# Degree-scaled graph aggregation, residual normalization, then top-two expert feed-forward

A Trainium2 kernel in raw Bass, and a series of changes to it. Each change is traced through the code, then its result is given.

The kernel first normalizes the rows of `x`, counts the degree of each source node with one-hot matmuls, and writes scaled rows to `y_tab`. Pool then gathers `y_tab` rows for groups of up to 896 edges into `ring`, VectorE builds one-hot matrices of the destinations, TensorE sums the rows through them into `ps_g`, and VectorE adds the sums into `acc`. A `flag` computed on the chip chooses between a fast path with a 64-wide window per group and a general path that walks 250-wide windows over all nodes. Blocks of 250 nodes then pass through the graph weights, a leaky maximum, a norm, a residual, a second normalization, and eight experts with a top-two mask. The engines are ordered by explicit semaphores, with `steps` chaining dependent VectorE instructions.

## The inputs

The reference program's inputs, by name, type and shape:

~~~text
x: float32 [6250, 256]
src: int32 [200000]
dst: int32 [200000]
L0_gnn_W1: float32 [256, 256]
L0_gnn_W2: float32 [256, 256]
L0_gnn_b: float32 [256]
L0_ffn_Wg: float32 [256, 8]
L0_ffn_bg: float32 [8]
L0_ffn_W1: float32 [8, 256, 512]
L0_ffn_b1: float32 [8, 512]
L0_ffn_W2: float32 [8, 512, 256]
L0_ffn_b2: float32 [8, 256]
~~~

## The kernel

This version passes the check below. Parts that the changes do not touch are left out, as marked.

~~~python
from contextlib import ExitStack
import concourse.bass as bass
from concourse import mybir
F32 = mybir.dt.float32
BF16 = mybir.dt.bfloat16
I32 = mybir.dt.int32
U32 = mybir.dt.uint32
ALU = mybir.AluOpType
ACT = mybir.ActivationFunctionType
AX = mybir.AxisListType
P = 128
EPS = 1e-5
TPG = 7
GE = TPG * P
GPI = 9
RING = 3
WIN = 64
NB = 250
SUB = 125
LEAD = 2
HC_COLS = 32
def steps(eng, sem, base):
    at = [0]
    def link(ins, after=None):
        at[0] += 1
        ins.then_inc(sem, 1)
        eng.wait_ge(sem, base + at[0])
        if after:
            after(eng)
    link.at = at
    return link
def bass_gnn_ffn(nc, x, src, dst, gw1, gw2, gb, wg, bg, w1, b1, w2, b2, out):
    N, D = x.shape
    NE = src.shape[0]
    E, _, H = w1.shape
    KC = D // P
    HCH = H // P
    NBLK = N // NB
    FULL = NE // GE
    NG = FULL + 1
    SHORT_TILES = 2
    SHORT = (NE - FULL * GE) // SHORT_TILES
    LASTJ = (NG - 1) // GPI
    LASTK = (NG - 1) % GPI
    ACCW = N + WIN
    RT = N // SUB
    XC = 5
    TC = RT // XC
    HCOL = NE // SUB
    LO = 64
    HI = -(-N // LO)
    MG = NG // 2
    assert NBLK * NB == N and NG % 2 == 0 and KC == 2 and SHORT * SHORT_TILES + FULL * GE == NE and SHORT <= P
    assert LASTJ == NBLK - 1 and HCOL % (2 * HC_COLS) == 0 and RT * SUB == N
    y_tab = nc.dram_tensor("y_tab", (N, D), F32, kind="Internal").ap()
    xn_tab = nc.dram_tensor("xn_tab", (N, D), F32, kind="Internal").ap()
    deg_tab = nc.dram_tensor("deg_tab", (HI * LO,), F32, kind="Internal").ap()
    r_tab = nc.dram_tensor("r_tab", (N,), F32, kind="Internal").ap()
    min_tab = nc.dram_tensor("min_tab", (NG,), I32, kind="Internal").ap()
    max_tab = nc.dram_tensor("max_tab", (NG,), I32, kind="Internal").ap()
    with ExitStack() as ctx:
        def sb(name, shape, dt=F32):
            return ctx.enter_context(nc.sbuf_tensor(name, shape, dt))
        def psum(name, shape):
            return ctx.enter_context(nc.psum_tensor(name, shape, F32))
        def sem(name):
            return ctx.enter_context(nc.semaphore(name))
# ... lines 68 to 75 left out
        idx_s = sb("idx_s", [SHORT, SHORT_TILES], U32)
        dst_s = sb("dst_s", [SHORT, SHORT_TILES], I32)
        loc = sb("loc", [P, RING, TPG])
        oh = sb("oh", [P, RING, TPG, WIN])
        gw_sb = sb("gw_sb", [P, 2, KC, D])
        gb_b = sb("gb_b", [SUB, D])
        wg_sb = sb("wg_sb", [P, KC, E])
        bg_b = sb("bg_b", [SUB, E])
        b1_sb = sb("b1_sb", [P, E, HCH])
        b2_sb = sb("b2_sb", [E, D])
        x_blk = sb("x_blk", [SUB, 2, D])
        xn_blk = sb("xn_blk", [SUB, 2, D])
        r_blk = sb("r_blk", [P, NB])
        rs = sb("rs", [P, KC, NB])
        u_t = sb("u_t", [P, KC, NB])
        v_t = sb("v_t", [P, KC, NB])
        emb = sb("emb", [SUB, 2, D])
        junk = sb("junk", [SUB, 2, D], BF16)
        x1 = sb("x1", [SUB, 2, D])
        xn2T = sb("xn2T", [P, KC, NB])
        gelu = sb("gelu", [P, 2, HCH, NB])
        accy = sb("accy", [SUB, 2, D])
        outb = sb("outb", [SUB, 2, D])
        ssq = sb("ssq", [SUB, 2])
        rn = sb("rn", [SUB, 2])
        stats = sb("stats", [SUB, 2, 6])
        mv = sb("mv", [SUB, 2, 2])
        rstd2 = sb("rstd2", [SUB, 2])
        score = sb("score", [SUB, 2, E])
        top = sb("top", [SUB, 2, 8])
        topi = sb("topi", [SUB, 2, 8], U32)
        topf = sb("topf", [SUB, 2, 8])
        mask = sb("mask", [SUB, 2, E])
        maskT = sb("maskT", [E, 2, SUB])
        ident = sb("ident", [P, P])
        iota_w = sb("iota_w", [P, WIN])
        iota_8 = sb("iota_8", [SUB, E])
        iota_nb = sb("iota_nb", [P, NB])
# ... lines 114 to 117 left out
        base_f = sb("base_f", [P, NG])
        flag_f = sb("flag_f", [1, 2])
        flag = sb("flag", [1, 1], I32)
        xbuf = wts[0:SUB, 0:RT * D].rearrange("p (t d) -> p t d", d=D)
        hi_b = wts[0:SUB, RT * D:RT * D + HCOL // 2].bitcast(BF16)
        lo_b = wts[0:SUB, RT * D + HCOL // 2:RT * D + HCOL].bitcast(BF16)
        rows0 = ring[:, 0:1, :, :].rearrange("p a t d -> p (a t) d")
        base_bi = rows0[:, 0, 0:NG].bitcast(I32)
        max_i = rows0[0:1, 1, 0:NG].bitcast(I32)
        thr = rows0[0:1, 2, :]
        span = rows0[0:1, 3, 0:NG]
        late = rows0[0:1, 4, 0:NG]
        a0 = 0
        def part(n):
            nonlocal a0
            a0 += n
            return acc[:, a0 - n:a0]
        src_i = part(HCOL)[0:SUB].bitcast(U32)
        hi_i = part(HCOL)[0:SUB].bitcast(U32)
        lo_i = part(HCOL)[0:SUB].bitcast(U32)
        iota_v = part(HI * HC_COLS // 2)[0:SUB].bitcast(BF16).rearrange("p (v c) -> p v c", c=HC_COLS)
        oh_hi = part(HI * HC_COLS)[0:SUB].bitcast(BF16).rearrange("p (b v c) -> p b v c", b=2, c=HC_COLS)
        oh_lo = part(LO * HC_COLS)[0:SUB].bitcast(BF16).rearrange("p (b v c) -> p b v c", b=2, c=HC_COLS)
        junk_t = part(TC * D // 2)[0:SUB].bitcast(BF16).rearrange("p (t d) -> p t d", d=D)
        dst_g = part(2 * GE)[0:MG].bitcast(I32).rearrange("p (s e) -> p s e", s=2)
        gmin = sb("gmin", [MG, 2], I32)
        gmax = sb("gmax", [MG, 2], I32)
        deg_hl = sb("deg_hl", [HI, LO])
        deg = rows0[0:SUB, 5, 0 * RT:1 * RT]
        r_col = rows0[0:SUB, 5, 1 * RT:2 * RT]
        negmean = rows0[0:SUB, 5, 2 * RT:3 * RT]
        rowsum = rows0[0:SUB, 5, 3 * RT:4 * RT]
        rowsq = rows0[0:SUB, 5, 4 * RT:5 * RT]
        std = rows0[0:SUB, 6, 0 * RT:1 * RT]
        rstd = rows0[0:SUB, 6, 1 * RT:2 * RT]
        nmr = rows0[0:SUB, 6, 2 * RT:3 * RT]
        eps_t = sb("eps_t", [SUB, 1])
        ps_g = psum("ps_g", [P, RING, 512])
        ps_h = psum("ps_h", [P, 2, 512])
        ps_y = psum("ps_y", [P, 2, 512])
        ps_a = psum("ps_a", [P, 512])
# ... lines 159 to 175 left out
        flag_chain = sem("flag_chain")
        flag_ready = sem("flag_ready")
        deg_done = sem("deg_done")
        deg_out = sem("deg_out")
# ... lines 180 to 182 left out
        r_out = sem("r_out")
        ln_sum = sem("ln_sum")
        ln_neg = sem("ln_neg")
        ln_sq = sem("ln_sq")
        ln_std = sem("ln_std")
        ln_scale = sem("ln_scale")
# ... lines 189 to 206 left out
        emb_ready = sem("emb_ready")
        ssq_ready = sem("ssq_ready")
        ssq_floor = sem("ssq_floor")
        norm_ready = sem("norm_ready")
        var_ready = sem("var_ready")
        std2_ready = sem("std2_ready")
        x1_done = sem("x1_done")
        xn2_ready = sem("xn2_ready")
        xn2T_done = sem("xn2T_done")
        xn2T_ready = sem("xn2T_ready")
        gate_done = sem("gate_done")
        gate_chain = sem("gate_chain")
        mask_ready = sem("mask_ready")
        maskT_done = sem("maskT_done")
        maskT_ready = sem("maskT_ready")
        b2_done = sem("b2_done")
        init_done = sem("init_done")
        hid_ready = sem("hid_ready")
        gelu_done = sem("gelu_done")
        y_ready = sem("y_ready")
        y_added = sem("y_added")
        stored = sem("stored")
        waited = sem("waited")
        gen_idx = sem("gen_idx")
        gen_rows = sem("gen_rows")
        gen_loc = sem("gen_loc")
        gen_oh = sem("gen_oh")
        gen_sum = sem("gen_sum")
        gen_acc = sem("gen_acc")
        gen_hot = ring[:, 1:2, :, :].rearrange("p a t d -> p (a t) d")[:, :, 0:NB]
        def settle(eng):
            eng.sem_inc(waited, 1)
        def path_flag(eng):
            eng.wait_ge(flag_ready, 1)
            return eng.value_load(flag[0:1, 0:1], min_val=0, max_val=1)
        block = ctx.enter_context(nc.Block())
        x_rows = x.rearrange("(p t) d -> p t d", t=RT)
        y_rows = y_tab.rearrange("(p t) d -> p t d", t=RT)
        xn_rows = xn_tab.rearrange("(p t) d -> p t d", t=RT)
        src_g = src[0:FULL * GE].rearrange("(g p j) -> p g j", p=P, j=TPG)
        dst_gr = dst[0:FULL * GE].rearrange("(g p j) -> p g j", p=P, j=TPG)
        src_sh = src[FULL * GE:NE].rearrange("(p j) -> p j", j=SHORT_TILES)
        dst_sh = dst[FULL * GE:NE].rearrange("(p j) -> p j", j=SHORT_TILES)
        ADD_INIT = 1
        def known(v, low):
            return not isinstance(v, int) or v >= low
        def shape_of(k, last):
            return (SHORT_TILES, SHORT) if last and k == LASTK else (TPG, P)
        @block.sync
        def _(sp):
            sp.dma_start(src_i, src.rearrange("(p c) -> p c", c=HCOL)).then_inc(src_in, 16)
            for c in range(XC):
                sp.dma_start(xbuf[:, c * TC:(c + 1) * TC, :], x_rows[:, c * TC:(c + 1) * TC, :]).then_inc(x_in[c], 16)
            whole = (MG - 1) * 2 * GE
            rest = NE - whole
# ... lines 262 to 279 left out
            for c in range(XC):
                sp.wait_ge(xn_ready, c + 1)
                sp.dma_start(xn_rows[:, c * TC:(c + 1) * TC, :], xbuf[:, c * TC:(c + 1) * TC, :]).then_inc(xn_out[c], 16)
            sp.wait_ge(deg_done, 1)
            sp.dma_start(deg_tab.rearrange("(p c) -> p c", c=LO), deg_hl[:, :]).then_inc(deg_out, 16)
# ... lines 285 to 288 left out
            for c in range(XC):
                sp.wait_ge(y_scaled, c + 1)
                sp.dma_start(y_rows[:, c * TC:(c + 1) * TC, :], xbuf[:, c * TC:(c + 1) * TC, :]).then_inc(y_out, 16)
            sp.wait_ge(y_out, 16 * XC)
            sp.wait_ge(r_out, 16)
# ... lines 294 to 297 left out
            def load_chunk(j, c):
                g = 3 * c
                k0 = j * GPI + g
                if isinstance(j, int) and j == LASTJ and g + 2 >= LASTK:
                    n = LASTK - g
                    pairs = [(idx[:, g:g + n, :], src_g[:, k0:k0 + n, :]), (dst_i[:, g:g + n, :], dst_gr[:, k0:k0 + n, :]),
                             (idx_s[:, :], src_sh), (dst_s[:, :], dst_sh)]
                else:
                    pairs = [(idx[:, g:g + 3, :], src_g[:, bass.ds(k0, 3), :]), (dst_i[:, g:g + 3, :], dst_gr[:, bass.ds(k0, 3), :])]
                for to, at in pairs:
                    sp.dma_start(to, at).then_inc(idx_in[c], 16)
            def load_block(b):
                at = b * NB
                sp.dma_start(x_blk[:, :, :], x[bass.ds(at, NB), :].rearrange("(s p) d -> p s d", s=2)).then_inc(blk_in, 16)
                sp.dma_start(xn_blk[:, :, :], xn_tab[bass.ds(at, NB), :].rearrange("(s p) d -> p s d", s=2)).then_inc(blk_in, 16)
                sp.dma_start(r_blk[:, :], r_tab[bass.ds(at, NB)].rearrange("(a n) -> a n", a=1).broadcast_to([P, NB])).then_inc(blk_in, 16)
            def store_block(b):
                sp.wait_ge(y_added, 8 * b + 8)
                sp.dma_start(out[bass.ds(b * NB, NB), :].rearrange("(s p) d -> p s d", s=2), outb[:, :, :]).then_inc(stored, 16)
            def iteration(j, edges, new, old):
                if edges:
                    sp.wait_ge(summed, GPI * j + 3)
                    load_chunk(j + 1, 0)
                if new:
                    sp.wait_ge(x1_done, j)
                if not (isinstance(j, int) and j >= NBLK):
                    load_block(j)
                if edges:
                    sp.wait_ge(summed, GPI * j + 6)
                    load_chunk(j + 1, 1)
                if old:
                    store_block(j - 2)
                if edges:
                    sp.wait_ge(summed, GPI * j + 9)
                    load_chunk(j + 1, 2)
# ... lines 333 to 360 left out
        def _(pool):
            nc.gpsimd.iota(iota_v, pattern=[[1, HI], [0, HC_COLS]], base=0, channel_multiplier=0,
                           allow_small_or_imprecise_dtypes=True).then_inc(pool_const, 1)
            nc.gpsimd.memset(zeros[:, :], 0.0).then_inc(pool_const, 1)
            nc.gpsimd.memset(eps_t[:, :], EPS).then_inc(pool_const, 1)
            nc.gpsimd.memset(ident[:, :], 0.0).then_inc(pool_const, 1)
            pool.wait_ge(pool_const, 4)
            nc.gpsimd.affine_select(out=ident[:, :], in_=ident[:, :], compare_op=ALU.not_equal, fill=1.0, base=0,
                                    pattern=[[-1, P]], channel_multiplier=1).then_inc(pool_const, 1)
            nc.gpsimd.memset(ones[:, :], 1.0).then_inc(pool_const, 1)
            for to, pat in ((iota_w[:, :], [[1, WIN]]), (iota_8[:, :], [[1, E]]), (iota_nb[:, :], [[1, NB]]),
                            (blk0[:, :], [[NB, NBLK]])):
                nc.gpsimd.iota(to, pattern=pat, base=0, channel_multiplier=0,
                               allow_small_or_imprecise_dtypes=True).then_inc(pool_const, 1)
            nc.gpsimd.iota(thr[:, 0:NBLK * GPI], pattern=[[NB, NBLK], [0, GPI]], base=0, channel_multiplier=0,
                           allow_small_or_imprecise_dtypes=True).then_inc(pool_const, 1)
            pool.wait_ge(hist_done, 1)
            pool.wait_ge(minmax_done, 2)
            nc.gpsimd.memset(acc[:, :], 0.0).then_inc(acc_zero, 1)
            def gather_group(slot, k, sem_, last=False):
                tiles, rows = shape_of(k, last)
                for t in range(tiles):
                    ix = idx_s[:, t:t + 1] if tiles != TPG else idx[:, k, t:t + 1]
                    pool.indirect_dma_start(out=ring[0:rows, slot, t, :], out_offset=None, in_=y_tab[:, :],
                                            in_offset=bass.IndirectOffsetOnAxis(ap=ix, axis=0)).then_inc(sem_, 16)
            def iteration(j, ks):
                for k in ks:
                    if k % 3 == 0:
                        pool.wait_ge(idx_in[k // 3], 32 * (j + 1) + (32 if isinstance(j, int) and j == LASTJ and k + 2 >= LASTK else 0))
                    if known(j * GPI + k - RING + 1, 1):
                        pool.wait_ge(summed, j * GPI + k - RING + 1)
                        settle(pool)
                    gather_group(k % RING, k, gathered[k % RING], isinstance(j, int) and j == LASTJ)
            pool.wait_ge(y_out, 16 * XC)
            pool.wait_ge(r_out, 16)
            fast = path_flag(pool)
            with pool.If(fast == 1):
                iteration(0, range(GPI))
                with pool.Fori(1, LASTJ) as j:
                    iteration(j, range(GPI))
                iteration(LASTJ, range(LASTK + 1))
            with pool.Else():
                with pool.Fori(0, FULL) as g:
                    pool.wait_ge(gen_idx, 32 * g + 32)
                    settle(pool)
                    gather_group(0, 0, gen_rows)
                pool.wait_ge(gen_idx, 32 * NG)
                gather_group(0, LASTK, gen_rows, True)
        @block.scalar
        def _(act):
            for c in range(XC):
                act.wait_ge(x_in[c], 16)
                if c:
                    act.wait_ge(ln_sum, c)
                for t in range(c * TC, (c + 1) * TC):
                    ins = nc.scalar.activation(junk_t[:, t % TC, :], xbuf[:, t, :], ACT.Copy, accum_out=rowsum[:, t:t + 1])
                ins.then_inc(ln_sum, 1)
            act.wait_ge(ln_sum, XC)
            nc.scalar.activation(negmean[:, :], rowsum[:, :], ACT.Copy, scale=-1.0 / D).then_inc(ln_neg, 1)
            act.wait_ge(ln_neg, 1)
            for t in range(RT):
                ins = nc.scalar.activation(junk_t[:, t % TC, :], xbuf[:, t, :], ACT.Square, bias=negmean[:, t:t + 1],
                                           accum_out=rowsq[:, t:t + 1])
                if t % TC == TC - 1:
                    ins.then_inc(ln_sq, 1)
                    act.wait_ge(ln_sq, t // TC + 1)
            act.wait_ge(pool_const, 4)
            nc.scalar.activation(std[:, :], rowsq[:, :], ACT.Sqrt, scale=1.0 / D, bias=eps_t[:, 0:1]).then_inc(ln_std, 1)
            act.wait_ge(ln_scale, 2)
            for t in range(RT):
                ins = nc.scalar.activation(xbuf[:, t, :], xbuf[:, t, :], ACT.Identity, scale=rstd[:, t:t + 1], bias=nmr[:, t:t + 1])
                if t % TC == TC - 1:
                    ins.then_inc(xn_ready, 1)
            def gelus(b, e):
                n = 8 * b + e
                if known(n, 2):
                    act.wait_ge(y_ready, n - 1)
                for half in range(2):
                    act.wait_ge(hid_ready, 2 * n + half + 1)
                    for c in (2 * half, 2 * half + 1):
                        ins = nc.scalar.activation(gelu[:, e % 2, c, :], ps_h[:, half, (c % 2) * NB:(c % 2 + 1) * NB],
                                                   ACT.Gelu, bias=b1_sb[:, e, c:c + 1])
                    ins.then_inc(gelu_done, 1)
            def iteration(j, new, old):
                b = j - 1
                if old:
                    gelus(b - 1, 5)
                if new:
                    act.wait_ge(emb_ready, b + 1)
                    if known(b, 1):
                        act.wait_ge(ssq_ready, b)
                    for s in range(2):
                        ins = nc.scalar.activation(junk[:, s, :], emb[:, s, :], ACT.Square, accum_out=ssq[:, s:s + 1])
                    ins.then_inc(ssq_ready, 1)
                    act.wait_ge(ssq_floor, b + 1)
                    nc.scalar.activation(rn[:, :], ssq[:, :], ACT.Sqrt).then_inc(norm_ready, 1)
                    act.wait_ge(var_ready, b + 1)
                    nc.scalar.activation(rstd2[:, :], mv[:, :, 1], ACT.Sqrt, bias=eps_t[:, 0:1]).then_inc(std2_ready, 1)
                if old:
                    gelus(b - 1, 6)
                    gelus(b - 1, 7)
                if new:
                    act.wait_ge(xn2T_done, b + 1)
                    nc.scalar.activation(xn2T[:, :, :], xnT_ps, ACT.Copy).then_inc(xn2T_ready, 1)
                    gelus(b, 0)
                    act.wait_ge(maskT_done, b + 1)
                    nc.scalar.activation(maskT[:, :, :], maskT_ps, ACT.Copy).then_inc(maskT_ready, 1)
                    for e in range(1, 5):
                        gelus(b, e)
            act.wait_ge(deg_in, 16)
            nc.scalar.activation(deg[:, :], deg[:, :], ACT.Sqrt).then_inc(deg_root, 1)
            act.wait_ge(const_in, 16 * 7)
            iteration(1, True, False)
            with act.Fori(2, NBLK + 1) as j:
                iteration(j, True, True)
            iteration(NBLK + 1, False, True)
        @block.tensor
        def _(pe):
# ... lines 479 to 490 left out
            def sum_group(j, k, last=False):
# ... lines 492 to 494 left out
                pe.wait_ge(gathered[k % RING], 16 * TPG * (3 * j + k // RING) + 16 * tiles)
                if known(g - RING + 1, 1):
                    pe.wait_ge(added, g - RING + 1)
                for h in range(KC):
                    for t in range(tiles):
                        nc.tensor.matmul(ps_g[:, k % RING, h * WIN:(h + 1) * WIN], ring[0:rows, k % RING, t, h * P:(h + 1) * P],
                                         oh[0:rows, k % RING, t, :], start=t == 0, stop=t == tiles - 1)
                for t in range(tiles):
                    ins = nc.tensor.matmul(ps_g[:, k % RING, KC * WIN:(KC + 1) * WIN], ones[0:rows, :],
                                           oh[0:rows, k % RING, t, :].bitcast(BF16)[:, 1::2], start=t == 0, stop=t == tiles - 1)
                ins.then_inc(summed, 1)
            def hidden(b, e):
# ... lines 507 to 509 left out
                for half in range(2):
                    if known(n, 1):
                        pe.wait_ge(gelu_done, 2 * n + half - 1)
                    for c in (2 * half, 2 * half + 1):
# ... lines 514 to 518 left out
            def output(b, e):
                n = 8 * b + e
                pe.wait_ge(gelu_done, 2 * n + 2)
                if known(n, 2):
                    pe.wait_ge(y_added, n - 1)
                for s in range(2):
                    for c in range(HCH):
                        ins = nc.tensor.matmul(ps_y[0:SUB, e % 2, s * D:(s + 1) * D], gelu[:, e % 2, c, s * SUB:(s + 1) * SUB],
                                               w2_sb[:, e, c, :], start=c == 0, stop=c == HCH - 1)
                ins.then_inc(y_ready, 1)
            def transpose_block(rows, done):
                for s in range(2):
                    for k in range(KC):
                        ins = nc.tensor.transpose(xnT_ps[:, k, s * SUB:(s + 1) * SUB], rows[:, s, k * P:(k + 1) * P],
                                                  ident[0:SUB, 0:SUB])
                ins.then_inc(done, 1)
            def iteration(j, ks, new, old, last=False):
                b = j - 1
                def grp(k):
                    if k in ks:
                        sum_group(j, k, last)
                grp(0)
                if new:
                    pe.wait_ge(blk_in, 48 * (b + 1))
                    if known(b, 1):
                        pe.wait_ge(init_done, b)
                    transpose_block(xn_blk, xnT_ready)
# ... lines 546 to 565 left out
                if new:
                    pe.wait_ge(xn2_ready, b + 1)
                    transpose_block(emb, xn2T_done)
                if old:
                    output(b - 1, 7)
# ... lines 571 to 603 left out
                iteration(LASTJ, range(LASTK + 1), True, True, last=True)
                iteration(NBLK, (), True, True)
                iteration(NBLK + 1, (), False, True)
            with pe.Else():
                def windows(g, tiles, rows):
                    with pe.Fori(0, NBLK) as w:
                        pe.wait_ge(gen_oh, NBLK * g + w + 1)
                        pe.wait_ge(gen_acc, NBLK * g + w + ADD_INIT)
                        for h in range(KC):
                            for t in range(tiles):
                                nc.tensor.matmul(ps_g[:, h, 0:NB], ring[0:rows, 0, t, h * P:(h + 1) * P], gen_hot[0:rows, t, :],
                                                 start=t == 0, stop=t == tiles - 1)
                        for t in range(tiles):
                            ins = nc.tensor.matmul(ps_g[:, KC, 0:NB], ones[0:rows, :], gen_hot[0:rows, t, :].bitcast(BF16)[:, 1::2],
                                                   start=t == 0, stop=t == tiles - 1)
                        ins.then_inc(gen_sum, 1)
                with pe.Fori(0, FULL) as g:
                    pe.wait_ge(gen_rows, 16 * TPG * g + 16 * TPG)
                    settle(pe)
                    windows(g, TPG, P)
                pe.wait_ge(gen_rows, 16 * TPG * FULL + 16 * SHORT_TILES)
                windows(FULL, SHORT_TILES, SHORT)
                pe.wait_ge(w_in, 32)
                iteration(1, (), True, False)
                with pe.Fori(2, NBLK + 1) as j:
                    iteration(j, (), True, True)
                iteration(NBLK + 1, (), False, True)
        @block.vector
        def _(dve):
            dve.wait_ge(src_in, 16)
            nc.vector.tensor_scalar(hi_i, src_i, 6, None, ALU.logical_shift_right).then_inc(hist_prep, 1)
            nc.vector.tensor_scalar(lo_i, src_i, LO - 1, None, ALU.bitwise_and).then_inc(hist_prep, 1)
            dve.wait_ge(hist_prep, 2)
            nc.vector.tensor_copy(hi_b, hi_i).then_inc(hist_prep, 1)
            nc.vector.tensor_copy(lo_b, lo_i).then_inc(hist_prep, 1)
            dve.wait_ge(hist_prep, 4)
            dve.wait_ge(pool_const, 1)
            def hot(col, b):
                for to, n, val in ((oh_hi, HI, hi_b), (oh_lo, LO, lo_b)):
                    v = val[:, bass.ds(col, HC_COLS)].rearrange("p (a c) -> p a c", a=1).broadcast_to([SUB, n, HC_COLS])
                    ins = nc.vector.tensor_tensor(to[:, b, :, :], iota_v[:, 0:n, :], v, ALU.is_equal)
                ins.then_inc(hist_oh, 1)
            HALF = HCOL // (2 * HC_COLS) // 2
# ... lines 647 to 654 left out
            dve.wait_ge(ln_scale, 1)
            nc.vector.tensor_tensor(nmr[:, :], negmean[:, :], rstd[:, :], ALU.mult).then_inc(ln_scale, 1)
            dve.wait_ge(dst_in, 48)
            nc.vector.tensor_reduce(gmin[:, :], dst_g, AX.X, ALU.min).then_inc(minmax_done, 1)
            nc.vector.tensor_reduce(gmax[:, :], dst_g, AX.X, ALU.max).then_inc(minmax_done, 1)
            with dve.Fori(HALF, HCOL // (2 * HC_COLS)) as i:
                for b in range(2):
                    dve.wait_ge(hist_used, 2 * i + b - 1)
                    hot(i * 2 * HC_COLS + b * HC_COLS, b)
            dve.wait_ge(base_in, 48)
            dve.wait_ge(pool_const, 11)
            link = steps(dve, flag_chain, 0)
            link(nc.vector.tensor_copy(base_f[:, :], base_bi))
            link(nc.vector.tensor_tensor(span, max_i, base_f[0:1, :], ALU.subtract))
            link(nc.vector.memset(late, 0.0))
            link(nc.vector.tensor_tensor(late[:, LEAD:NG], thr[:, 0:NG - LEAD], base_f[0:1, LEAD:NG], ALU.subtract))
            link(nc.vector.tensor_reduce(flag_f[:, 0:1], span, AX.X, ALU.max))
            link(nc.vector.tensor_reduce(flag_f[:, 1:2], late, AX.X, ALU.max))
            link(nc.vector.tensor_scalar(flag_f[:, 0:1], flag_f[:, 0:1], -1.0, None, ALU.is_le))
            link(nc.vector.tensor_scalar(flag_f[:, 1:2], flag_f[:, 1:2], 0.0, None, ALU.is_le))
            nc.vector.tensor_tensor(flag[:, :], flag_f[:, 0:1], flag_f[:, 1:2], ALU.mult).then_inc(flag_ready, 1)
            dve.wait_ge(hist_done, 1)
            nc.vector.tensor_scalar(deg_hl[:, :], hist, 1.0, None, ALU.max).then_inc(deg_done, 1)
            dve.wait_ge(deg_root, 1)
            nc.vector.reciprocal(r_col[:, :], deg[:, :]).then_inc(r_ready, 1)
            dve.wait_ge(r_ready, 1)
            dve.wait_ge(xn_ready, XC)
            for c in range(XC):
                dve.wait_ge(xn_out[c], 16)
                part_ = xbuf[:, c * TC:(c + 1) * TC, :]
                rr = r_col[:, c * TC:(c + 1) * TC].rearrange("p (t a) -> p t a", a=1).broadcast_to([SUB, TC, D])
                nc.vector.tensor_tensor(part_, part_, rr, ALU.mult).then_inc(y_scaled, 1)
            dve.wait_ge(const_in, 16 * 7)
            dve.wait_ge(acc_zero, 1)
            def hot_group(j, k, last=False):
                g = GPI * j + k
                tiles, rows = shape_of(k, last)
                extra = 32 if isinstance(j, int) and j == LASTJ and 3 * (k // 3) + 2 >= LASTK else 0
                dve.wait_ge(idx_in[k // 3], 32 * (j + 1) + extra)
                if known(g - RING + 1, 1):
                    dve.wait_ge(summed, g - RING + 1)
                d = dst_s[:, :] if tiles != TPG else dst_i[:, k, :]
                base = base_f[0:rows, bass.ds(g, 1)].broadcast_to([rows, tiles])
                nc.vector.tensor_tensor(loc[0:rows, k % RING, 0:tiles], d, base, ALU.subtract).then_inc(loc_ready, 1)
                dve.wait_ge(loc_ready, g + 1)
                iw = iota_w[0:rows, :].rearrange("p (a w) -> p a w", a=1).broadcast_to([rows, tiles, WIN])
                lc = loc[0:rows, k % RING, 0:tiles].rearrange("p (t a) -> p t a", a=1).broadcast_to([rows, tiles, WIN])
                nc.vector.tensor_tensor(oh[0:rows, k % RING, 0:tiles, :], iw, lc, ALU.is_equal).then_inc(onehot, 1)
            def add_group(j, k):
                g = GPI * j + k
                first = dve.value_load(base_i[0:1, bass.ds(g, 1)], min_val=0, max_val=N - 1)
                dve.wait_ge(summed, g + 1)
                if known(g, 1):
                    dve.wait_ge(added, g)
                to = acc3[:, :, bass.ds(first, WIN)]
                fr = ps_g[:, k % RING, 0:3 * WIN].rearrange("p (c w) -> p c w", c=3)
                nc.vector.tensor_tensor(to, to, fr, ALU.add).then_inc(added, 1)
            def add_expert(b, e):
# ... lines 713 to 718 left out
                to = outb if e == E - 1 else accy
                if e == E - 1 and known(b, 1):
                    dve.wait_ge(stored, 16 * b)
                for s in range(2):
# ... lines 723 to 726 left out
            def iteration(j, ks, new, old, last=False, general=False):
                b = j - 1
                def grp(k):
                    if k in ks:
                        add_group(j, k)
                        nk = k + 2
                        if nk < GPI:
                            if not last or nk <= LASTK:
                                hot_group(j, nk, last)
                        elif not last:
                            hot_group(j + 1, nk - GPI)
                grp(0)
                grp(1)
                if new:
                    link = steps(dve, uv_chain, 3 * b)
                    dve.wait_ge(blk_in, 48 * (b + 1))
                    dve.wait_ge(xnT_ready, b + 1)
                    if known(b, 1):
                        dve.wait_ge(z_ready, b)
                    if general:
# ... lines 747 to 759 left out
                if new:
                    link = steps(dve, z_chain, 6 * b)
                    dve.wait_ge(z_ready, b + 1)
                    bias = gb_b[:, :].rearrange("p (a d) -> p a d", a=1).broadcast_to([SUB, 2, D])
                    if known(b, 1):
                        dve.wait_ge(xn2T_done, b)
                    link(nc.vector.tensor_tensor(emb[:, :, :], z_ps, bias, ALU.add))
                    nc.vector.scalar_tensor_tensor(out=emb[:, :, :], in0=emb[:, :, :], scalar=0.01, in1=emb[:, :, :],
                                                   op0=ALU.mult, op1=ALU.max).then_inc(emb_ready, 1)
                    dve.wait_ge(emb_ready, b + 1)
                    dve.wait_ge(ssq_ready, b + 1)
                    nc.vector.tensor_scalar(ssq[:, :], ssq[:, :], 1e-24, None, ALU.max).then_inc(ssq_floor, 1)
                    dve.wait_ge(norm_ready, b + 1)
                    link(nc.vector.reciprocal(rn[:, :], rn[:, :]))
                    for s in range(2):
                        ins = nc.vector.scalar_tensor_tensor(out=x1[:, s, :], in0=emb[:, s, :], scalar=rn[:, s:s + 1],
                                                             in1=x_blk[:, s, :], op0=ALU.mult, op1=ALU.add)
                        if s == 0:
# ... lines 778 to 780 left out
                    for s in range(2):
                        link(nc.vector.bn_stats(stats[:, s, :], x1[:, s, :]), settle)
                    for s in range(2):
                        ins = nc.vector.bn_aggr(mv[:, s, :], stats[:, s, :])
# ... lines 785 to 787 left out
                    for s in range(2):
                        ins = nc.vector.tensor_scalar(emb[:, s, :], x1[:, s, :], mv[:, s, 0:1], rstd2[:, s:s + 1],
                                                      ALU.subtract, ALU.mult)
                    ins.then_inc(xn2_ready, 1)
# ... lines 792 to 800 left out
                if new:
                    link = steps(dve, gate_chain, 9 * b)
                    dve.wait_ge(gate_done, b + 1)
                    bias = bg_b[:, :].rearrange("p (a e) -> p a e", a=1).broadcast_to([SUB, 2, E])
                    link(nc.vector.tensor_tensor(score[:, :, :], gate_ps, bias, ALU.add), settle)
                    for s in range(2):
                        link(nc.vector.max(top[:, s, :], score[:, s, :]), settle)
                    for s in range(2):
                        link(nc.vector.max_index(topi[:, s, :], top[:, s, :], score[:, s, :]), settle)
                    link(nc.vector.tensor_copy(topf[:, :, :], topi[:, :, :]))
                    for s in range(2):
                        link(nc.vector.tensor_scalar(mask[:, s, :], iota_8[:, :], topf[:, s, 0:1], None, ALU.is_equal))
                        ins = nc.vector.scalar_tensor_tensor(out=mask[:, s, :], in0=iota_8[:, :], scalar=topf[:, s, 1:2],
                                                             in1=mask[:, s, :], op0=ALU.is_equal, op1=ALU.add)
# ... lines 815 to 820 left out
                if new:
                    dve.wait_ge(b2_done, b + 1)
                    if known(b, 1):
                        dve.wait_ge(y_added, 8 * b)
                    nc.vector.tensor_tensor(accy[:, :, :], x1[:, :, :], z_ps, ALU.add).then_inc(init_done, 1)
# ... lines 826 to 839 left out
                iteration(NBLK, (), True, True)
                iteration(NBLK + 1, (), False, True)
            with dve.Else():
                nc.vector.memset(loc[:, 1, :], 0.0).then_inc(gen_acc, ADD_INIT)
                def windows(g, d, tiles, rows):
                    with dve.Fori(0, NBLK) as w:
                        dve.wait_ge(gen_acc, NBLK * g + w + ADD_INIT)
                        first = blk0[0:rows, bass.ds(w, 1)].broadcast_to([rows, tiles])
                        nc.vector.tensor_tensor(loc[0:rows, 0, 0:tiles], d, first, ALU.subtract).then_inc(gen_loc, 1)
                        dve.wait_ge(gen_loc, NBLK * g + w + 1)
                        it = iota_nb[0:rows, :].rearrange("p (a w) -> p a w", a=1).broadcast_to([rows, tiles, NB])
                        lc = loc[0:rows, 0, 0:tiles].rearrange("p (t a) -> p t a", a=1).broadcast_to([rows, tiles, NB])
                        nc.vector.tensor_tensor(gen_hot[0:rows, 0:tiles, :], it, lc, ALU.is_equal).then_inc(gen_oh, 1)
                        dve.wait_ge(gen_sum, NBLK * g + w + 1)
                        to = acc3[:, :, bass.ds(w * NB, NB)]
                        nc.vector.tensor_tensor(to, to, ps_g[:, :, 0:NB], ALU.add).then_inc(gen_acc, 1)
                with dve.Fori(0, FULL) as g:
                    dve.wait_ge(gen_idx, 32 * g + 32)
                    settle(dve)
                    windows(g, dst_i[:, 0, :], TPG, P)
                dve.wait_ge(gen_idx, 32 * NG)
                windows(FULL, dst_s[:, :], SHORT_TILES, SHORT)
                iteration(1, (), True, False, general=True)
                with dve.Fori(2, NBLK + 1) as j:
                    iteration(j, (), True, True, general=True)
                iteration(NBLK + 1, (), False, True, general=True)
_INS = ['x', 'src', 'dst', 'L0_gnn_W1', 'L0_gnn_W2', 'L0_gnn_b', 'L0_ffn_Wg', 'L0_ffn_bg', 'L0_ffn_W1', 'L0_ffn_b1',
        'L0_ffn_W2', 'L0_ffn_b2']
def kernel(**inputs):
    import numpy as _np
    import concourse.bacc as _bacc
    from concourse import mybir as _mybir
    from concourse.bass_utils import run_bass_kernel_spmd as _run
    nc = _bacc.Bacc("TRN2", target_bir_lowering=False, num_devices=1)
    arrays, args = {}, []
    for name in _INS:
# ... lines 876 to 881 left out
        args.append(nc.dram_tensor(f"in_{name}", a.shape, _mybir.dt.from_np(a.dtype), kind="ExternalInput").ap())
    shape = inputs['x'].shape
    args.append(nc.dram_tensor("out_0", shape, _mybir.dt.float32, kind="ExternalOutput").ap())
# ... lines 885 to 888 left out
~~~

## The check

Each version is built for the chip and then run in the instruction-level simulator with its race detector on. The run must end, and the outputs must be finite and agree with the reference within bounds. A version can fail by a data race (a PSUM bank conflict among them), a semaphore race, a deadlock, NaN or inf, wrong values, a read of memory that it has not written, or a refusal by the build. The simulator fills memory that was never written with NaN and refuses most reads of bytes that still belong to an earlier tile.

## Change 1, to the kernel above

~~~diff
--- before.py
+++ after.py
@@ -235,7 +235,7 @@
         gen_acc = sem("gen_acc")
         gen_hot = ring[:, 1:2, :, :].rearrange("p a t d -> p (a t) d")[:, :, 0:NB]
         def settle(eng):
-            eng.sem_inc(waited, 1)
+            eng.wait_ge(flag_ready, 1)
         def path_flag(eng):
             eng.wait_ge(flag_ready, 1)
             return eng.value_load(flag[0:1, 0:1], min_val=0, max_val=1)
@@ -386,10 +386,11 @@
             def iteration(j, ks):
                 for k in ks:
                     if k % 3 == 0:
+                        settle(pool)
                         pool.wait_ge(idx_in[k // 3], 32 * (j + 1) + (32 if isinstance(j, int) and j == LASTJ and k + 2 >= LASTK else 0))
                     if known(j * GPI + k - RING + 1, 1):
+                        settle(pool)
                         pool.wait_ge(summed, j * GPI + k - RING + 1)
-                        settle(pool)
                     gather_group(k % RING, k, gathered[k % RING], isinstance(j, int) and j == LASTJ)
             pool.wait_ge(y_out, 16 * XC)
             pool.wait_ge(r_out, 16)
@@ -670,7 +671,7 @@
             link(nc.vector.tensor_tensor(late[:, LEAD:NG], thr[:, 0:NG - LEAD], base_f[0:1, LEAD:NG], ALU.subtract))
             link(nc.vector.tensor_reduce(flag_f[:, 0:1], span, AX.X, ALU.max))
             link(nc.vector.tensor_reduce(flag_f[:, 1:2], late, AX.X, ALU.max))
-            link(nc.vector.tensor_scalar(flag_f[:, 0:1], flag_f[:, 0:1], -1.0, None, ALU.is_le))
+            link(nc.vector.tensor_scalar(flag_f[:, 0:1], flag_f[:, 0:1], float(WIN - 1), None, ALU.is_le))
             link(nc.vector.tensor_scalar(flag_f[:, 1:2], flag_f[:, 1:2], 0.0, None, ALU.is_le))
             nc.vector.tensor_tensor(flag[:, :], flag_f[:, 0:1], flag_f[:, 1:2], ALU.mult).then_inc(flag_ready, 1)
             dve.wait_ge(hist_done, 1)
~~~

The change makes `settle` wait on `flag_ready` instead of incrementing `waited`, places it ahead of the Pool waits in `iteration`, and raises the `span` limit from -1.0 to `WIN - 1`. Two things are to be checked: whether `flag` is 1 only where every group's destinations fit the `WIN`-wide window that `add_group` adds, and whether each `gather_group` starts only after its `idx_in` and `summed` waits are met.

`span` is `max_i` minus `base_f`, one entry per group, and the compare now yields 1.0 for a maximum of at most 63. `flag` multiplies this by the `late` test, so one wider group gives 0 and the `Else` branches run, whose `windows` walk 250 columns at a time over all `NBLK` blocks. With `flag` at 1, `loc` lies in 0 to 63 and `iota_w` has 64 columns, so each edge matches one. `ACCW = N + WIN` leaves room for a window at `first = N - 1`.

In Pool's `iteration` both waits still stand before `gather_group`. `settle` waits for a `flag_ready` of 1, which `path_flag(pool)` has already seen, so it passes at once. `load_chunk` adds 2 x 16 = 32, matching `32 * (j + 1)`, and the two short loads supply the extra 32. For group g, `summed` at g - 2 means group g - 3, the last user of slot `k % RING`, is summed. The Trainium skill (DMA: Bandwidth & Descriptors) puts semaphore waits on the issuing sequencer before dispatch, so each gather follows the waits issued ahead of it; groups 0 to 2 need no `summed` wait because their slots have no earlier group.

Verdict: it passes the check.

Result: the version passed the check.

## Change 2, to the kernel above

~~~diff
--- before.py
+++ after.py
@@ -90,7 +90,7 @@
         u_t = sb("u_t", [P, KC, NB])
         v_t = sb("v_t", [P, KC, NB])
         emb = sb("emb", [SUB, 2, D])
-        junk = sb("junk", [SUB, 2, D], BF16)
+        junk = sb("junk", [SUB, D])
         x1 = sb("x1", [SUB, 2, D])
         xn2T = sb("xn2T", [P, KC, NB])
         gelu = sb("gelu", [P, 2, HCH, NB])
@@ -138,7 +138,6 @@
         iota_v = part(HI * HC_COLS // 2)[0:SUB].bitcast(BF16).rearrange("p (v c) -> p v c", c=HC_COLS)
         oh_hi = part(HI * HC_COLS)[0:SUB].bitcast(BF16).rearrange("p (b v c) -> p b v c", b=2, c=HC_COLS)
         oh_lo = part(LO * HC_COLS)[0:SUB].bitcast(BF16).rearrange("p (b v c) -> p b v c", b=2, c=HC_COLS)
-        junk_t = part(TC * D // 2)[0:SUB].bitcast(BF16).rearrange("p (t d) -> p t d", d=D)
         dst_g = part(2 * GE)[0:MG].bitcast(I32).rearrange("p (s e) -> p s e", s=2)
         gmin = sb("gmin", [MG, 2], I32)
         gmax = sb("gmax", [MG, 2], I32)
@@ -410,20 +409,17 @@
         def _(act):
             for c in range(XC):
                 act.wait_ge(x_in[c], 16)
-                if c:
-                    act.wait_ge(ln_sum, c)
                 for t in range(c * TC, (c + 1) * TC):
-                    ins = nc.scalar.activation(junk_t[:, t % TC, :], xbuf[:, t, :], ACT.Copy, accum_out=rowsum[:, t:t + 1])
+                    ins = nc.scalar.activation(junk[:, :], xbuf[:, t, :], ACT.Copy, accum_out=rowsum[:, t:t + 1])
                 ins.then_inc(ln_sum, 1)
             act.wait_ge(ln_sum, XC)
             nc.scalar.activation(negmean[:, :], rowsum[:, :], ACT.Copy, scale=-1.0 / D).then_inc(ln_neg, 1)
             act.wait_ge(ln_neg, 1)
             for t in range(RT):
-                ins = nc.scalar.activation(junk_t[:, t % TC, :], xbuf[:, t, :], ACT.Square, bias=negmean[:, t:t + 1],
+                ins = nc.scalar.activation(junk[:, :], xbuf[:, t, :], ACT.Square, bias=negmean[:, t:t + 1],
                                            accum_out=rowsq[:, t:t + 1])
-                if t % TC == TC - 1:
-                    ins.then_inc(ln_sq, 1)
-                    act.wait_ge(ln_sq, t // TC + 1)
+            ins.then_inc(ln_sq, 1)
+            act.wait_ge(ln_sq, 1)
             act.wait_ge(pool_const, 4)
             nc.scalar.activation(std[:, :], rowsq[:, :], ACT.Sqrt, scale=1.0 / D, bias=eps_t[:, 0:1]).then_inc(ln_std, 1)
             act.wait_ge(ln_scale, 2)
@@ -447,10 +443,8 @@
                     gelus(b - 1, 5)
                 if new:
                     act.wait_ge(emb_ready, b + 1)
-                    if known(b, 1):
-                        act.wait_ge(ssq_ready, b)
-                    for s in range(2):
-                        ins = nc.scalar.activation(junk[:, s, :], emb[:, s, :], ACT.Square, accum_out=ssq[:, s:s + 1])
+                    for s in range(2):
+                        ins = nc.scalar.activation(junk[:, :], emb[:, s, :], ACT.Square, accum_out=ssq[:, s:s + 1])
                     ins.then_inc(ssq_ready, 1)
                     act.wait_ge(ssq_floor, b + 1)
                     nc.scalar.activation(rn[:, :], ssq[:, :], ACT.Sqrt).then_inc(norm_ready, 1)
@@ -670,7 +664,7 @@
             link(nc.vector.tensor_tensor(late[:, LEAD:NG], thr[:, 0:NG - LEAD], base_f[0:1, LEAD:NG], ALU.subtract))
             link(nc.vector.tensor_reduce(flag_f[:, 0:1], span, AX.X, ALU.max))
             link(nc.vector.tensor_reduce(flag_f[:, 1:2], late, AX.X, ALU.max))
-            link(nc.vector.tensor_scalar(flag_f[:, 0:1], flag_f[:, 0:1], -1.0, None, ALU.is_le))
+            link(nc.vector.tensor_scalar(flag_f[:, 0:1], flag_f[:, 0:1], float(WIN - 1), None, ALU.is_le))
             link(nc.vector.tensor_scalar(flag_f[:, 1:2], flag_f[:, 1:2], 0.0, None, ALU.is_le))
             nc.vector.tensor_tensor(flag[:, :], flag_f[:, 0:1], flag_f[:, 1:2], ALU.mult).then_inc(flag_ready, 1)
             dve.wait_ge(hist_done, 1)
~~~

The change replaces `junk_t` and the two-slot `junk` with one float32 row, drops several ScalarE waits on `ln_sum`, `ln_sq` and `ssq_ready`, and raises the `span` limit to `WIN - 1`. Two things are to be checked: whether successive activations that write `junk` are ordered as the race detector requires, and whether `flag` selects the fast path only where every group's destinations fit `WIN`.

`junk` is now `[SUB, D]`, and for each `t` ScalarE runs `nc.scalar.activation(junk[:, :], xbuf[:, t, :], ACT.Copy, accum_out=rowsum[:, t:t + 1])`, so all of these write the same row. The wait on `x_in[c]` concerns a load, and `ins.then_inc(ln_sum, 1)` comes only after a chunk's last activation. Nothing between t = 0 and t = 1 waits for the first to complete. The Trainium skill (ScalarE: Activation LUTs) measures back-to-back ACTIVATEs as overlapping, so place in the queue does not finish the first write. The second write of `junk` is an unordered write after write, which the detector counts as a data race.

The `Square` loop and the `s` loop over `emb` repeat the fault, but the `Copy` loop precedes them in the program. The sums go to distinct `rowsum` columns, so the unordered writes share only the discarded row; the broken rule is the detector's.

`flag` needs a maximum `span` of at most 63, and `iota_w` covers offsets 0 to 63, so the path choice is sound. The `junk` writes decide.

Verdict: it fails with a data race.

Result: the version failed with a data race.

~~~text
RaceCondition: Single-core race (core 0)
WRITE(junk) without proper synchronization with prior op WRITE(junk) which is Activation instruction #1, but this WRITE is only synchronized with Activation instructions through #0.
Prior Instruction I-1014 : ACT Activation wait:S[x_in0]>=16 out=[dt.float32@junk_set:[[256, 125], [1, 256]], dt.float32@ring_set+1430:[[5376, 125], [1, 1]]] in=[dt.float32@wts_set:[[16384, 125], [1, 256]], 0, 1, 0] func=ActivationFunctionType.Copy 
Current Instruction I-1015 : ACT Activation out=[dt.float32@junk_set:[[256, 125], [1, 256]], dt.float32@ring_set+1431:[[5376, 125], [1, 1]]] in=[dt.float32@wts_set+256:[[16384, 125], [1, 256]], 0, 1, 0] func=ActivationFunctionType.Copy 
~~~

## Change 3, to the kernel above

~~~diff
--- before.py
+++ after.py
@@ -618,8 +618,8 @@
                                                    start=t == 0, stop=t == tiles - 1)
                         ins.then_inc(gen_sum, 1)
                 with pe.Fori(0, FULL) as g:
+                    settle(pe)
                     pe.wait_ge(gen_rows, 16 * TPG * g + 16 * TPG)
-                    settle(pe)
                     windows(g, TPG, P)
                 pe.wait_ge(gen_rows, 16 * TPG * FULL + 16 * SHORT_TILES)
                 windows(FULL, SHORT_TILES, SHORT)
@@ -670,7 +670,7 @@
             link(nc.vector.tensor_tensor(late[:, LEAD:NG], thr[:, 0:NG - LEAD], base_f[0:1, LEAD:NG], ALU.subtract))
             link(nc.vector.tensor_reduce(flag_f[:, 0:1], span, AX.X, ALU.max))
             link(nc.vector.tensor_reduce(flag_f[:, 1:2], late, AX.X, ALU.max))
-            link(nc.vector.tensor_scalar(flag_f[:, 0:1], flag_f[:, 0:1], -1.0, None, ALU.is_le))
+            link(nc.vector.tensor_scalar(flag_f[:, 0:1], flag_f[:, 0:1], float(WIN - 1), None, ALU.is_le))
             link(nc.vector.tensor_scalar(flag_f[:, 1:2], flag_f[:, 1:2], 0.0, None, ALU.is_le))
             nc.vector.tensor_tensor(flag[:, :], flag_f[:, 0:1], flag_f[:, 1:2], ALU.mult).then_inc(flag_ready, 1)
             dve.wait_ge(hist_done, 1)
@@ -854,8 +854,8 @@
                         to = acc3[:, :, bass.ds(w * NB, NB)]
                         nc.vector.tensor_tensor(to, to, ps_g[:, :, 0:NB], ALU.add).then_inc(gen_acc, 1)
                 with dve.Fori(0, FULL) as g:
+                    settle(dve)
                     dve.wait_ge(gen_idx, 32 * g + 32)
-                    settle(dve)
                     windows(g, dst_i[:, 0, :], TPG, P)
                 dve.wait_ge(gen_idx, 32 * NG)
                 windows(FULL, dst_s[:, :], SHORT_TILES, SHORT)
~~~

The change moves `settle` ahead of the `gen_rows` and `gen_idx` waits in the TensorE and VectorE general loops, and raises the `span` limit from -1.0 to `WIN - 1`. Two things are to be checked: whether those waits still hold back each `windows` call until `ring` and `dst_i` are loaded, and whether `flag` is 1 only where the fast path's `WIN`-wide sums cover every destination.

On TensorE the order is now `settle(pe)`, `pe.wait_ge(gen_rows, 16 * TPG * g + 16 * TPG)`, `windows(g, TPG, P)`. `settle` only increments `waited`, so it holds nothing back wherever it stands. `gather_group(0, 0, gen_rows)` issues seven gathers of 16, or 112 per group, and the wait asks for 112(g + 1), the total for groups 0 to g. On VectorE the wait for 32g + 32 on `gen_idx` likewise stands directly before `windows`, whose first subtraction reads `dst_i[:, 0, :]`. Both waits still guard their readers.

The first factor of `flag` is now a maximum `span` of at most 63; one span of 64 gives 0 and the general loops run. With `flag` at 1, `loc` is 0 to 63 and `iota_w` has those 64 values. `sum_group` fills columns 0 to 191 of one bank in three groups, one after another. The Trainium skill (PSUM — Partial Sum Buffer) states that a group's first matmul clears the bank's bits, not its data, so finished columns survive. `add_group` waits for `summed` at g + 1, then adds all 192.

Verdict: it passes the check.

Result: the version passed the check.
